# Graph neural network layers with adjacency aggregation and expert feed-forward blocks

A Trainium2 kernel in raw Bass, and a series of changes to it. Each change is traced through the code, then its result is given.

In `adjacency_phase` vector builds one-hot slots, tensor sums them into windows of 16 destination nodes in PSUM, scalar copies the windows into one of two halves of `ATB`, and sync stores each finished half as one of 25 row blocks of `adj`. In `aggregate` sync loads those blocks into five slots of `ATB`, tensor multiplies each with the high and low parts in `HL`, scalar scales the low part into `TMP`, and vector combines both into `c.R`. For the kind "mean" tensor then transposes each tile of `c.R` into PSUM banks 5 to 7, scalar copies out the high half-precision part, and vector takes the remainder as the low part. Other phases project, run dense layers and experts, and store `X`. Counting semaphores, some given an initial increment, order the engines and the DMAs.

## The inputs

The reference program's inputs, by name, type and shape:

~~~text
x: float32 [3125, 256]
src: int32 [50000]
dst: int32 [50000]
L0_gnn_W1l: float32 [512, 256]
L0_gnn_b1: float32 [512]
L0_gnn_W1r: float32 [512, 256]
L0_gnn_W2l: float32 [256, 512]
L0_gnn_b2: float32 [256]
L0_gnn_W2r: float32 [256, 512]
L0_ffn_Wg: float32 [256, 8]
L0_ffn_bg: float32 [8]
L0_ffn_W1: float32 [8, 256, 512]
L0_ffn_b1: float32 [8, 512]
L0_ffn_W2: float32 [8, 512, 256]
L0_ffn_b2: float32 [8, 256]
L1_gnn_weight: float32 [256, 256]
L1_gnn_bias: float32 [256]
L1_gnn_conv_w: float32 [2, 256, 256]
L1_gnn_conv_b: float32 [2, 256]
L1_ffn_gate_w: float32 [256, 8]
L1_ffn_gate_b: float32 [8]
L1_ffn_W1: float32 [8, 256, 512]
L1_ffn_b1: float32 [8, 512]
L1_ffn_W2: float32 [8, 512, 256]
L1_ffn_b2: float32 [8, 256]
~~~

## The kernel

This version passes the check below. Parts that the changes do not touch are left out, as marked.

~~~python
from contextlib import ExitStack
import numpy as np
import concourse.bass as bass
from concourse import mybir
from concourse.bass import ds
F32 = mybir.dt.float32
F16 = mybir.dt.float16
I32 = mybir.dt.int32
ALU = mybir.AluOpType
ACT = mybir.ActivationFunctionType
AX = mybir.AxisListType
ABSMAX = bass.bass_isa.ReduceOp.absmax
P = 128
N_NODES = 3125
N_EDGES = 50000
D = 256
KB = D // P
TILES = -(-N_NODES // P)
NP = TILES * P
TAIL = N_NODES - (TILES - 1) * P
U = 5
GROUPS = TILES // U
CHUNK = U * P
HALF = CHUNK // 2
ETILES = -(-N_EDGES // P)
ECOLS = 512
EPAD_DST = 4096
WIN = 16
WPB = P // WIN
WINDOWS = NP // WIN
WCOLS = TILES * WIN
HID = 512
HB = HID // P
E = 8
SLOTS = 4
ATCOLS = TILES * P
XS = 256.0
EXPO = 0x7F800000
GNNW = 4096 + 1536 + 32
class Scratch:
    def __init__(self, ap):
        self.ap, self.at = ap, 0
# ... lines 43 to 46 left out
class Core:
    def __init__(self, nc, ctx, dram):
# ... lines 49 to 105 left out
        self.PS = ctx.enter_context(nc.psum_tensor("psum", [P, 8, 512], F32))
    def sb(self, name, shape, dt):
        return self.ctx.enter_context(self.nc.sbuf_tensor(name, shape, dt))
    def sem(self, name):
        self.sems.append(self.nc.alloc_semaphore(name=name))
        return self.sems[-1]
# ... lines 112 to 116 left out
    def rows(self, t, j):
        return t[:, ds(j * D, D)]
    def cols(self, t, j):
        return t[:].rearrange("p (k n) -> p k n", k=KB)[:, :, ds(j * P, P)]
def setup_phase(c):
    nc, dram = c.nc, c.dram
    stage = c.ATB[:].bitcast(F32)
    words = Scratch(c.G[:])
    more = Scratch(c.HL[:].bitcast(F32))
# ... lines 126 to 134 left out
    KEY, CMB, MROW = c.KEY, c.CMB, c.MROW
# ... lines 136 to 139 left out
    with nc.Block() as block:
        @block.sync
        def _(sp):
            sp.wait_ge(zeroed, 3)
            full = (TILES - 1) * P
            for n, (t, name) in enumerate(((src, "src"), (dst, "dst"))):
                a = dram[name]
                sp.dma_start(t[:, 0:3, :], a[0:3 * P * P].rearrange("(c r e) -> r c e", c=3, r=P)).then_inc(ld_e, 16)
                at, whole = 3 * P * P, (N_EDGES - 3 * P * P) // P
                sp.dma_start(t[0:whole, 3, :], a[at:at + whole * P].rearrange("(r e) -> r e", e=P)).then_inc(ld_e, 16)
                at += whole * P
                sp.dma_start(t[whole:whole + 1, 3, 0:N_EDGES - at], a[at:].rearrange("(r e) -> r e", r=1)).then_inc(ld_e, 16)
            x3 = c.X[:].rearrange("p (t d) -> p t d", d=D)
            sp.dma_start(x3[:, 0:TILES - 1, :], dram["x"][0:full].rearrange("(t p) d -> p t d", p=P)).then_inc(ld_x, 16)
            sp.dma_start(x3[0:TAIL, TILES - 1, :], dram["x"][full:]).then_inc(ld_x, 16)
            sp.dma_start(stage[:, 0:GNNW], dram["gnn_w"]).then_inc(ld_w, 16)
            sp.dma_start(c.COLB[:], dram["col_bias"]).then_inc(ld_b, 16)
            for n, name in enumerate(("L0_gnn_b2", "conv_b0", "conv_b1")):
                sp.dma_start(c.ROWB[:, n, :], dram[name].partition_broadcast(P)).then_inc(ld_b, 16)
            for n, name in enumerate(("L0_ffn_bg", "L1_ffn_gate_b")):
                sp.dma_start(c.GATEB[:, n, :], dram[name].partition_broadcast(P)).then_inc(ld_b, 16)
            sp.dma_start(c.FB1[:], dram["ffn_b1"]).then_inc(ld_b, 16)
            for n, name in enumerate(("L0_ffn_b2", "L1_ffn_b2")):
                sp.dma_start(c.FB2[:, n, :], dram[name]).then_inc(ld_b, 16)
            sp.wait_ge(ld_x, 32)
            sp.wait_ge(dve, SETUP_META)
            sp.dma_start(dram["meta"].rearrange("(g p) -> p g", p=P), wint, allow_slow_non_contiguous=True).then_inc(meta_out, 16)
            sp.wait_ge(meta_out, 16)
            sp.dma_start(MROW, dram["meta"].rearrange("(a w) -> a w", a=1)).then_inc(meta_in, 16)
            sp.wait_ge(meta_in, 16)
        @block.gpsimd
        def _(pool_e):
            g = nc.gpsimd
            g.memset(c.ident[:], 0.0).then_inc(consts, 1)
            g.memset(ones[:], 1.0).then_inc(consts, 1)
            g.memset(c.EPSP[:], -0.5).then_inc(consts, 1)
            g.iota(c.IOTA[:], [[1, WCOLS]], base=0, channel_multiplier=0, allow_small_or_imprecise_dtypes=True).then_inc(consts, 1)
            g.iota(tidx[:], [[1, ECOLS]], base=0, channel_multiplier=0, allow_small_or_imprecise_dtypes=True).then_inc(consts, 1)
            g.iota(widx[:], [[P, 2]], base=0, channel_multiplier=1, allow_small_or_imprecise_dtypes=True).then_inc(consts, 1)
            g.iota(c.WNEG[:], [[-P, WINDOWS]], base=0, channel_multiplier=0, allow_small_or_imprecise_dtypes=True).then_inc(consts, 1)
            g.iota(c.EDIFF[:], [[1, E], [-1, E]], base=0, channel_multiplier=0, allow_small_or_imprecise_dtypes=True).then_inc(consts, 1)
            pool_e.wait_ge(consts, 8)
            g.affine_select(out=c.ident[:], in_=c.ident[:], compare_op=ALU.not_equal, fill=1.0, base=0,
                            pattern=[[-1, P]], channel_multiplier=1).then_inc(consts, 1)
            pool_e.wait_ge(dve, SETUP_MAX)
            g.partition_all_reduce(c.MXR[:, 0:9], c.MX[:, 0:9], P, ABSMAX).then_inc(pool, 1)
        @block.vector
        def _(v):
# ... lines 188 to 236 left out
            for g in range(2):
                step(nc.vector.scalar_tensor_tensor(fv[:, g, :], tidx[:], -float(ECOLS), inr[:, g, :], ALU.add, ALU.mult))
                step(nc.vector.scalar_tensor_tensor(ev[:, g, :], tidx[:], 1.0, inr[:, g, :], ALU.add, ALU.mult))
            v.wait_ge(dve, n[0])
            step(nc.vector.tensor_reduce(wst[:, 0, :], fv[:], AX.X, ALU.min))
            step(nc.vector.tensor_reduce(wst[:, 1, :], ev[:], AX.X, ALU.max))
            v.wait_ge(dve, n[0])
            step(nc.vector.tensor_scalar(wst[:, 2, :], wst[:, 0, :], float(ECOLS), None, ALU.add))
            step(nc.vector.tensor_scalar(wst[:, 3, :], wst[:, 1, :], 1.0, None, ALU.max))
            v.wait_ge(dve, n[0])
            step(nc.vector.scalar_tensor_tensor(wst[:, 4, :], wst[:, 3, :], -1.0, wst[:, 2, :], ALU.add, ALU.min))
            v.wait_ge(dve, n[0])
            step(nc.vector.tensor_tensor(wst[:, 5, :], wst[:, 3, :], wst[:, 4, :], ALU.subtract))
            v.wait_ge(dve, n[0])
            step(nc.vector.scalar_tensor_tensor(wst[:, 6, :], wst[:, 5, :], 1024.0, wst[:, 4, :], ALU.mult, ALU.add))
            v.wait_ge(dve, n[0])
            step(nc.vector.tensor_copy(wint, wst[:, 6, :]))
# ... lines 254 to 260 left out
            v.wait_ge(dve, n[0])
            step(nc.vector.scalar_tensor_tensor(c.MX[:, 9:10], c.MX[:, 0:1], 512.0, c.MX[:, 7:8], ALU.mult, ALU.add))
            step(nc.vector.scalar_tensor_tensor(c.MX[:, 10:11], c.MX[:, 2:3], 256.0, c.MX[:, 8:9], ALU.mult, ALU.add))
            v.wait_ge(dve, n[0])
            step(nc.vector.tensor_scalar(c.MX[:, 0:11], c.MX[:, 0:11], 1e-30, None, ALU.max))
            v.wait_ge(dve, n[0])
            step(nc.vector.tensor_scalar(c.SIG[:, 0:11].bitcast(I32), c.MX[:, 0:11].bitcast(I32), EXPO, EXPO, ALU.bitwise_and, ALU.bitwise_xor))
            step(nc.vector.tensor_scalar(c.PK[:, 0:11].bitcast(I32), c.MX[:, 0:11].bitcast(I32), EXPO, None, ALU.bitwise_and))
            v.wait_ge(dve, n[0])
# ... lines 270 to 280 left out
        def _(t):
            t.wait_ge(dve, SETUP_DIAG)
            for k in range(4):
                m = nc.tensor.transpose(c.PS[:, 0, k * P:(k + 1) * P], keyf[:, k, :], c.ident[:])
            m.then_inc(pe, 1)
            for k in range(4):
                m = nc.tensor.transpose(c.PS[:, 1, k * P:(k + 1) * P], cmbf[:, k, :], c.ident[:])
            m.then_inc(pe, 1)
            for k in range(8):
                m = nc.tensor.matmul(c.PS[:, 2 + k // 4, k % 4 * P:(k % 4 + 1) * P], ones, diag[:, k, :], start=True, stop=True)
            m.then_inc(pe, 1)
SETUP_MAX = 9
SETUP_DIAG = SETUP_MAX + 12 + 8
SETUP_META = SETUP_DIAG + 2 + 2 + 2 + 4 + 2 + 2 + 1 + 1 + 1 + 1
class Windows:
    def __init__(self, c, eng, tag):
        self.c, self.eng = c, eng
        self.ranges = [eng.alloc_register(f"{tag}_range{k}") for k in range(WPB)]
        self.tile, self.count, self.visited = (eng.alloc_register(f"{tag}_{x}") for x in ("tile", "count", "visited"))
        eng.reg_mov(self.visited, 0)
    def load(self, b):
        self.eng.load(self.ranges, self.c.MROW[0:1, ds(b * WPB, WPB)])
    def tiles(self, k):
        self.eng.reg_alu(self.tile, self.ranges[k], 1023, ALU.bitwise_and)
        self.eng.reg_alu(self.count, self.ranges[k], 10, ALU.logical_shift_right)
        return self.eng.snap(self.count, min_val=1, max_val=ETILES)
    def here(self):
        tile = self.eng.snap(self.tile, min_val=0, max_val=ETILES - 1)
        visited = self.eng.snap(self.visited, min_val=0, max_val=WINDOWS * ETILES)
        return tile, visited, visited & (SLOTS - 1)
    def next(self):
        self.eng.reg_add(self.tile, self.tile, 1)
        self.eng.reg_add(self.visited, self.visited, 1)
def adjacency_phase(c):
    nc = c.nc
    OHK, OHC, DEG, DTMP = c.OHK, c.OHC, c.DEG, c.DTMP
# ... lines 317 to 319 left out
    deg_full, deg_free = c.sem("degree_summed"), c.sem("degree_copied")
    stored = c.sem("block_stored")
    dv, pl = c.sem("degree_steps"), c.sem("degree_pow")
    with nc.Block() as block:
        @block.vector
        def _(v):
            walk = Windows(c, v, "dve")
            with v.Fori(0, TILES) as b:
                walk.load(b)
                for k in range(WPB):
                    wneg = c.WNEG[:, ds(b * WPB + k, 1)]
                    with v.Fori(0, walk.tiles(k)):
                        tile, visited, slot = walk.here()
                        v.wait_ge(hot_used, visited + 1)
                        nc.vector.tensor_scalar(OHC[:, ds(slot * WCOLS, WCOLS)], c.IOTAH[:], c.CMB[:, ds(tile, 1)], None, ALU.is_equal)
                        nc.vector.tensor_scalar(OHK[:, ds(slot * P, P)], c.IOTA[:, 0:P], c.KEY[:, ds(tile, 1)], wneg, ALU.subtract, ALU.is_equal).then_inc(hot, 1)
                        walk.next()
            v.wait_ge(deg_free, TILES + 1)
            nc.vector.tensor_scalar(DTMP[:], DEG[:], 1.0, None, ALU.max).then_inc(dv, 1)
            v.wait_ge(dv, 1)
            nc.vector.reciprocal(c.INV[:], DTMP[:]).then_inc(dv, 1)
            nc.vector.tensor_scalar(DEG[:], DEG[:], 1.0, None, ALU.add).then_inc(dv, 1)
        @block.tensor
        def _(t):
            t.sem_inc(hot_used, SLOTS)
            walk = Windows(c, t, "pe")
            with t.Fori(0, TILES) as b:
                walk.load(b)
                for k in range(WPB):
                    out = c.PS[:, k % 2, 0:WCOLS]
                    t.wait_ge(win_free, b * WPB + k + 1)
                    nc.tensor.matmul(out, c.ZERO[:], c.IOTAH[:], start=True, stop=False)
                    with t.Fori(0, walk.tiles(k)):
                        _, visited, slot = walk.here()
                        t.wait_ge(hot, visited + 1)
                        nc.tensor.matmul(out, OHK[:, ds(slot * P, P)], OHC[:, ds(slot * WCOLS, WCOLS)], start=False, stop=False).then_inc(hot_used, 1)
                        walk.next()
                    nc.tensor.matmul(out, c.ZERO[:], c.IOTAH[:], start=False, stop=True).then_inc(win_full, 1)
                t.wait_ge(win_free, b * WPB + WPB + 2)
                t.wait_ge(deg_free, b + 1)
                for s in range(TILES):
                    m = nc.tensor.matmul(c.PS[:, 2, 0:1], c.ATB[:, ds((b & 1) * ATCOLS + s * P, P)], c.ONE[:], start=(s == 0), stop=(s == TILES - 1))
                m.then_inc(deg_full, 1)
        @block.scalar
        def _(a):
            a.sem_inc(win_free, 2)
            a.sem_inc(deg_free, 1)
            with a.Fori(0, TILES) as b:
                for k in range(WPB):
                    a.wait_ge(win_full, b * WPB + k + 1)
                    half = c.ATB[:, ds((b & 1) * ATCOLS, ATCOLS)].rearrange("p (s d) -> p s d", d=P)
                    nc.scalar.copy(half[:, :, k * WIN:(k + 1) * WIN], c.PS[:, k % 2, 0:WCOLS].rearrange("p (s d) -> p s d", d=WIN)).then_inc(win_free, 1)
                a.wait_ge(deg_full, b + 1)
                nc.scalar.copy(DEG[:, ds(b, 1)], c.PS[:, 2, 0:1]).then_inc(deg_free, 1)
                a.wait_ge(stored, b * 16 + 1)
        @block.sync
        def _(sp):
            before, copied, row, half = (sp.alloc_register(f"store_{x}") for x in ("before", "copied", "row", "half"))
            sp.sem_inc(stored, 1)
            for register, first in ((before, 1), (copied, WPB + 2), (row, 0), (half, 0)):
                sp.reg_mov(register, first)
            with sp.Fori(0, TILES) as b:
                sp.wait_ge(stored, before)
                sp.wait_ge(win_free, copied)
                sp.dma_start(c.dram["adj"].rearrange("a p n -> (a p) n")[ds(sp.snap(row, min_val=0, max_val=(TILES - 1) * P), P)],
                             c.ATB[:, ds(sp.snap(half, min_val=0, max_val=ATCOLS), ATCOLS)]).then_inc(stored, 16)
                for register, add in ((before, 16), (copied, WPB), (row, P)):
                    sp.reg_add(register, register, add)
                sp.reg_alu(half, half, ATCOLS, ALU.bitwise_xor)
            sp.wait_ge(stored, TILES * 16 + 1)
        @block.gpsimd
        def _(g):
            g.wait_ge(dv, 3)
            nc.gpsimd.tensor_tensor(c.DINV[:], DEG[:], c.EPSP[:], ALU.pow).then_inc(pl, 1)
def turn(c, tag, source, dst_h, dst_l, nodes):
    nc = c.nc
    ST = c.ST
    V = c.STV
    stat, dv, pl = c.sem(f"{tag}_stats"), c.sem(f"{tag}_moments"), c.sem(f"{tag}_rsqrt")
    row, up, hi, lo = c.sem(f"{tag}_row"), c.sem(f"{tag}_turned"), c.sem(f"{tag}_hi"), c.sem(f"{tag}_lo")
    kept = c.sem(f"{tag}_kept")
    kept_hi = c.sem(f"{tag}_kept_hi")
    with nc.Block() as block:
        @block.vector
        def _(v):
            v.sem_inc(lo, U)
            if source == "norm":
                with v.Fori(0, TILES) as j:
                    nc.vector.bn_stats(ST[:, ds(j * 6, 6)], c.rows(c.X, j)).then_inc(stat, 1)
                v.wait_ge(stat, TILES)
                s = ST[:].rearrange("p (t s) -> p s t", s=6)
                nc.vector.tensor_tensor(V[:, 0, :], s[:, 1, :], s[:, 4, :], ALU.add).then_inc(dv, 1)
                nc.vector.tensor_tensor(V[:, 1, :], s[:, 1, :], s[:, 4, :], ALU.subtract).then_inc(dv, 1)
                nc.vector.tensor_tensor(V[:, 2, :], s[:, 2, :], s[:, 5, :], ALU.add).then_inc(dv, 1)
                v.wait_ge(dv, 3)
                nc.vector.tensor_scalar(V[:, 0, :], V[:, 0, :], 0.5, None, ALU.mult).then_inc(dv, 1)
                nc.vector.tensor_tensor(V[:, 1, :], V[:, 1, :], V[:, 1, :], ALU.mult).then_inc(dv, 1)
                nc.vector.tensor_scalar(V[:, 2, :], V[:, 2, :], 1.0 / D, 1e-5, ALU.mult, ALU.add).then_inc(dv, 1)
                v.wait_ge(dv, 6)
                nc.vector.scalar_tensor_tensor(V[:, 1, :], V[:, 1, :], 0.25, V[:, 2, :], ALU.mult, ALU.add).then_inc(dv, 1)
                v.wait_ge(pl, 1)
                nc.vector.tensor_scalar(V[:, 2, :], V[:, 3, :], XS, None, ALU.mult).then_inc(dv, 1)
                v.wait_ge(dv, 8)
            with v.Fori(0, GROUPS) as i:
                for u in range(U):
                    j = i * U + u
                    v.wait_ge(up, j + 1)
                    if nodes:
                        v.wait_ge(kept, j + 1)
                    if source == "norm":
                        nc.vector.tensor_scalar(c.R[:, u, :], c.rows(c.X, j), V[:, 0, ds(j, 1)], V[:, 2, ds(j, 1)], ALU.subtract, ALU.mult).then_inc(row, 1)
                    else:
                        nc.vector.tensor_scalar(c.R[:, u, :], c.rows(c.G, j), c.SCL[:, 0:1], None, ALU.mult).then_inc(row, 1)
                for u in range(U):
                    j = i * U + u
                    v.wait_ge(hi, j + 1)
                    nc.vector.tensor_tensor(c.cols(dst_l, j), c.PS[:, u, 0:D].rearrange("p (k n) -> p k n", k=KB), c.cols(dst_h, j), ALU.subtract).then_inc(lo, 1)
        @block.gpsimd
        def _(g):
            if source == "norm":
                g.wait_ge(dv, 7)
                nc.gpsimd.tensor_tensor(V[:, 3, :], V[:, 1, :], c.EPSP[:], ALU.pow).then_inc(pl, 1)
            if nodes:
                g.sem_inc(kept, U)
                with g.Fori(0, GROUPS) as i:
                    for u in range(U):
                        j = i * U + u
                        g.wait_ge(row, j + 1)
                        nc.gpsimd.tensor_copy(c.HL[:, ds(j * 2 * D, D)], c.R[:, u, :]).then_inc(kept_hi, 1)
                        g.wait_ge(kept_hi, j + 1)
                        nc.gpsimd.tensor_tensor(c.HL[:, ds(j * 2 * D + D, D)], c.R[:, u, :], c.HL[:, ds(j * 2 * D, D)], ALU.subtract).then_inc(kept, 1)
        @block.tensor
        def _(t):
            t.sem_inc(up, U)
            with t.Fori(0, GROUPS) as i:
                for u in range(U):
                    j = i * U + u
                    t.wait_ge(row, j + 1)
                    t.wait_ge(lo, j + 1)
                    nc.tensor.transpose(c.PS[:, u, 0:P], c.R[:, u, 0:P], c.ident[:])
                    nc.tensor.transpose(c.PS[:, u, P:D], c.R[:, u, P:D], c.ident[:]).then_inc(up, 1)
        @block.scalar
        def _(a):
            with a.Fori(0, GROUPS) as i:
                for u in range(U):
                    j = i * U + u
                    a.wait_ge(up, j + 1 + U)
                    nc.scalar.copy(c.cols(dst_h, j), c.PS[:, u, 0:D].rearrange("p (k n) -> p k n", k=KB)).then_inc(hi, 1)
def aggregate(c, tag, kind):
    nc = c.nc
    arrived = [c.sem(f"{tag}_block{u}") for u in range(U)]
    summed, low, row = c.sem(f"{tag}_summed"), c.sem(f"{tag}_low"), c.sem(f"{tag}_row")
    up, hi, lo = c.sem(f"{tag}_turned"), c.sem(f"{tag}_hi"), c.sem(f"{tag}_lo")
    used = c.sem(f"{tag}_row_used")
    looped = c.sem(f"{tag}_looped")
    biased = c.sem(f"{tag}_biased")
    conv = kind in ("conv", "last")
    with nc.Block() as block:
        def turn_tile(t, i, u):
            j = i * U + u
            t.wait_ge(row, j + 1 + U)
            t.wait_ge(lo, j + 1)
            bank = 5 + u % 3
            nc.tensor.transpose(c.PS[:, bank, 0:P], c.R[:, u, 0:P], c.ident[:])
            nc.tensor.transpose(c.PS[:, bank, P:D], c.R[:, u, P:D], c.ident[:]).then_inc(up, 1)
        def copy_hi(a, i, u):
            j = i * U + u
            a.wait_ge(up, j + 2)
            nc.scalar.copy(c.cols(c.MTh, j), c.PS[:, 5 + u % 3, 0:D].rearrange("p (k n) -> p k n", k=KB)).then_inc(hi, 1)
        def low_part(v, i, u):
            j = i * U + u
            v.wait_ge(hi, j + 1)
            nc.vector.tensor_tensor(c.cols(c.MTl, j), c.PS[:, 5 + u % 3, 0:D].rearrange("p (k n) -> p k n", k=KB), c.cols(c.MTh, j), ALU.subtract).then_inc(lo, 1)
        @block.sync
        def _(sp):
            for u in range(U):
                sp.dma_start(c.ATB[:, u * ATCOLS:(u + 1) * ATCOLS], c.dram["adj"][u]).then_inc(arrived[u], 16)
            with sp.Fori(1, GROUPS) as i:
                for u in range(U):
                    row, multiplied = sp.snap((i * U + u) * P), sp.snap(i * U + (u - U + 1))
                    sp.wait_ge(summed, multiplied)
                    sp.dma_start(c.ATB[:, u * ATCOLS:(u + 1) * ATCOLS], c.dram["adj"].rearrange("a p n -> (a p) n")[ds(row, P)]).then_inc(arrived[u], 16)
        @block.tensor
        def _(t):
            if kind == "mean":
                t.sem_inc(up, 1)
            with t.Fori(0, GROUPS) as i:
                for u in range(U):
                    j = i * U + u
                    t.wait_ge(arrived[u], i * 16 + 16)
                    t.wait_ge(row, j + 1)
                    for s in range(TILES):
                        m = nc.tensor.matmul(c.PS[:, u, :], c.ATB[:, u * ATCOLS + s * P:u * ATCOLS + (s + 1) * P],
                                             c.HL[:, s * 2 * D:(s + 1) * 2 * D], start=(s == 0), stop=(s == TILES - 1))
                    m.then_inc(summed, 1)
                    if kind == "mean" and u > 0:
                        turn_tile(t, i, u - 1)
                if kind == "mean":
                    turn_tile(t, i, U - 1)
        @block.scalar
        def _(a):
            with a.Fori(0, GROUPS) as i:
                for u in range(U):
                    j = i * U + u
                    a.wait_ge(summed, j + 1)
                    a.wait_ge(row, j + 1)
                    nc.scalar.mul(c.TMP[:, u, :], c.PS[:, u, D:2 * D], c.SCL[:, ds(j, 1)]).then_inc(low, 1)
                    if kind == "mean" and u > 0:
                        copy_hi(a, i, u - 1)
                if kind == "mean":
                    copy_hi(a, i, U - 1)
        @block.vector
        def _(v):
            v.sem_inc(row, U)
            if kind == "mean":
                v.sem_inc(lo, 2)
            if conv:
                v.sem_inc(used, U)
            with v.Fori(0, GROUPS) as i:
                for u in range(U):
                    j = i * U + u
                    v.wait_ge(low, j + 1)
                    if kind == "mean":
                        v.wait_ge(up, i * U + 1)
                    else:
                        v.wait_ge(used, j + 1)
                    nc.vector.scalar_tensor_tensor(c.R[:, u, :], c.PS[:, u, 0:D], c.SCL[:, ds(j, 1)], c.TMP[:, u, :], ALU.mult, ALU.add).then_inc(row, 1)
                    if conv:
                        v.wait_ge(row, j + 1 + U)
                        nc.vector.scalar_tensor_tensor(c.R[:, u, :], c.rows(c.G, j), c.DINV[:, ds(j, 1)], c.R[:, u, :], ALU.mult, ALU.add).then_inc(looped, 1)
                    if kind == "mean" and u > 0:
                        low_part(v, i, u - 1)
                if kind == "mean":
                    low_part(v, i, U - 1)
                if conv:
                    for u in range(U):
                        j = i * U + u
                        v.wait_ge(biased, j + 1)
                        if kind == "conv":
                            nc.vector.tensor_scalar(c.rows(c.G, j), c.R[:, u, :], 0.0, None, ALU.max).then_inc(used, 1)
                        else:
                            nc.vector.scalar_tensor_tensor(c.rows(c.X, j), c.R[:, u, :], 0.0, c.rows(c.X, j), ALU.max, ALU.add).then_inc(used, 1)
        @block.gpsimd
        def _(g):
            if kind == "mean":
                return
            if kind == "residual":
                g.sem_inc(used, U)
            with g.Fori(0, GROUPS) as i:
                for u in range(U):
                    j = i * U + u
                    if kind == "residual":
                        g.wait_ge(row, j + 1 + U)
                        nc.gpsimd.tensor_tensor(c.rows(c.X, j), c.rows(c.X, j), c.R[:, u, :], ALU.add).then_inc(used, 1)
                    else:
                        g.wait_ge(looped, j + 1)
                        nc.gpsimd.tensor_tensor(c.R[:, u, :], c.R[:, u, :], c.ROWB[:, 1 if kind == "conv" else 2, :], ALU.add).then_inc(biased, 1)
def pairs(wh, wl, xh, xl):
    return ((wh, xh), (wh, xl), (wl, xh))
def dense(c, tag, hb_count, operands, w, w2, w2_cols, act_scale, bias0, hid_scale, evac):
    nc = c.nc
    HT = c.HL[:].rearrange("p (a n) -> p a n", n=CHUNK)
    full, act, split = c.sem(f"{tag}_hidden"), c.sem(f"{tag}_relu"), c.sem(f"{tag}_split")
    out_full, out_free = c.sem(f"{tag}_out"), c.sem(f"{tag}_out_copied")
    split_hi = c.sem(f"{tag}_split_hi")
    ow = w2_cols
    def ht(i, part, hb, u):
        return c.HL[:, ds(((i & 1) * 8 + part * 4 + hb) * CHUNK + u * P, P)]
    with nc.Block() as block:
        @block.tensor
        def _(t):
            def first(i):
                for hb in range(hb_count):
                    t.wait_ge(act, i * hb_count + hb + 1)
                    for half in range(2):
                        out = c.PS[:, 2 * (hb % 2) + half, 0:HALF]
                        todo = []
                        for w0, xh, xl in operands:
                            for kb in range(KB):
                                a = w0 + kb * hb_count * P + hb * P
                                for wp, x in ((0, xh), (0, xl), (1, xh)):
                                    todo.append((w[:, wp, a:a + P], x[:, ds(i * CHUNK + (kb * NP + half * HALF), HALF)]))
                        for n, (l, r) in enumerate(todo):
                            m = nc.tensor.matmul(out, l, r, start=(n == 0), stop=(n == len(todo) - 1))
                    m.then_inc(full, 1)
            def second(i):
                t.wait_ge(split, i * hb_count + hb_count + 2)
                for u in range(U):
                    t.wait_ge(out_free, i * U + u + 1)
                    out = c.PS[:, 4 + u % 3, 0:ow]
                    n = 0
                    for hb in range(hb_count):
                        for hp, wp in ((0, 0), (1, 0), (0, 1)):
                            a = w2 + hb * ow
                            m = nc.tensor.matmul(out, ht(i, hp, hb, u), w[:, wp, a:a + ow], start=(n == 0), stop=(n == 3 * hb_count - 1))
                            n += 1
                    m.then_inc(out_full, 1)
            first(0)
            with t.Fori(1, GROUPS) as i:
                first(i)
                second(i - 1)
            second(GROUPS - 1)
        @block.scalar
        def _(a):
            a.sem_inc(act, 2)
            with a.Fori(0, GROUPS) as i:
                for hb in range(hb_count):
                    a.wait_ge(full, i * hb_count + hb + 1)
                    a.wait_ge(split, i * hb_count + hb + 1)
                    nc.scalar.activation(c.HF[:, hb % 2, :].rearrange("p (a n) -> p a n", a=2), c.PS[:, 2 * (hb % 2):2 * (hb % 2) + 2, 0:HALF], ACT.Relu,
                                         bias=c.COLB[:, bias0 + hb:bias0 + hb + 1], scale=act_scale).then_inc(act, 1)
        @block.vector
        def _(v):
            v.sem_inc(split, 2)
            v.sem_inc(out_free, 2)
            def splits(i):
                for hb in range(hb_count):
                    v.wait_ge(act, i * hb_count + hb + 3)
                    h = c.HL[:, ds(((i & 1) * 8 + hb) * CHUNK, CHUNK)]
                    l = c.HL[:, ds(((i & 1) * 8 + 4 + hb) * CHUNK, CHUNK)]
                    nc.vector.tensor_scalar(h, c.HF[:, hb % 2, :], hid_scale, None, ALU.mult).then_inc(split_hi, 1)
                    v.wait_ge(split_hi, i * hb_count + hb + 1)
                    nc.vector.scalar_tensor_tensor(l, c.HF[:, hb % 2, :], hid_scale, h, ALU.mult, ALU.subtract).then_inc(split, 1)
            def outs(i):
                for u in range(U):
                    v.wait_ge(out_full, i * U + u + 1)
                    evac(nc.vector, i * U + u, c.PS[:, 4 + u % 3, 0:ow]).then_inc(out_free, 1)
            splits(0)
            with v.Fori(1, GROUPS) as i:
                splits(i)
                outs(i - 1)
            outs(GROUPS - 1)
def scale_rows(c, tag, factors, split):
    nc = c.nc
    dv, pl = c.sem(f"{tag}_steps"), c.sem(f"{tag}_max")
    with nc.Block() as block:
        @block.vector
        def _(v):
            nc.vector.tensor_reduce(c.MX[:, 11:12], c.G[:], AX.X, ALU.max, apply_absolute_value=True).then_inc(dv, 1)
            v.wait_ge(pl, 1)
            nc.vector.tensor_scalar(c.MX[:, 11:12], c.MXR[:, 11:12], 1e-30, None, ALU.max).then_inc(dv, 1)
            v.wait_ge(dv, 2)
            nc.vector.tensor_scalar(c.SIG[:, 11:12].bitcast(I32), c.MX[:, 11:12].bitcast(I32), EXPO, EXPO, ALU.bitwise_and, ALU.bitwise_xor).then_inc(dv, 1)
            nc.vector.tensor_scalar(c.PK[:, 11:12].bitcast(I32), c.MX[:, 11:12].bitcast(I32), EXPO, None, ALU.bitwise_and).then_inc(dv, 1)
            v.wait_ge(dv, 4)
            if split:
                nc.vector.tensor_scalar(c.SIG[:, 11:12], c.SIG[:, 11:12], 8192.0, None, ALU.mult).then_inc(dv, 1)
                nc.vector.tensor_scalar(c.SCL[:], factors[:], c.PK[:, 11:12], 2.0 ** -14, ALU.mult, ALU.mult).then_inc(dv, 1)
                v.wait_ge(dv, 5)
                hl = c.HL[:].rearrange("p (t d) -> p t d", d=2 * D)
                g3 = c.G[:].rearrange("p (t d) -> p t d", d=D)
                nc.vector.tensor_scalar(hl[:, :, 0:D], g3, c.SIG[:, 11:12], None, ALU.mult).then_inc(dv, 1)
                v.wait_ge(dv, 7)
                nc.vector.scalar_tensor_tensor(hl[:, :, D:2 * D], g3, c.SIG[:, 11:12], hl[:, :, 0:D], ALU.mult, ALU.subtract).then_inc(dv, 1)
            else:
                nc.vector.tensor_scalar(c.SCL[:, 0:1], c.SIG[:, 11:12], 8192.0, None, ALU.mult).then_inc(dv, 1)
                nc.vector.tensor_scalar(c.SCL[:, 1:2], c.PK[:, 11:12], 2.0 ** -14, None, ALU.mult).then_inc(dv, 1)
        @block.gpsimd
        def _(g):
            g.wait_ge(dv, 1)
            nc.gpsimd.partition_all_reduce(c.MXR[:, 11:12], c.MX[:, 11:12], P, ABSMAX).then_inc(pl, 1)
# ... lines 681 to 685 left out
        def _(v):
            for n, op in enumerate(ops):
                if n:
                    v.wait_ge(dv, n)
                op(nc.vector).then_inc(dv, 1)
def project(c, tag, w0, factor):
    nc = c.nc
    full, free = c.sem(f"{tag}_out"), c.sem(f"{tag}_copied")
    with nc.Block() as block:
        @block.tensor
        def _(t):
            with t.Fori(0, GROUPS) as i:
                for u in range(U):
                    j = i * U + u
                    t.wait_ge(free, j + 1)
                    n = 0
                    for kb in range(KB):
                        for x, wp in ((c.XTh, 0), (c.XTl, 0), (c.XTh, 1)):
                            m = nc.tensor.matmul(c.PS[:, u, 0:D], x[:, ds(j * P + kb * NP, P)], c.G1W[:, wp, w0 + kb * D:w0 + (kb + 1) * D],
                                                 start=(n == 0), stop=(n == 3 * KB - 1))
                            n += 1
                    m.then_inc(full, 1)
        @block.scalar
        def _(a):
            a.sem_inc(free, U)
            with a.Fori(0, GROUPS) as i:
                for u in range(U):
                    j = i * U + u
                    a.wait_ge(full, j + 1)
                    nc.scalar.mul(c.rows(c.G, j), c.PS[:, u, 0:D], factor[:, ds(j, 1)]).then_inc(free, 1)
def experts(c, tag, layer, softmax):
    nc = c.nc
    stage = c.ATB[:].bitcast(F32)
    STG = stage[:, 0:4096]
    W = c.ATB[:, 8192:16384]
    HT = c.G[:].bitcast(F16)
    S, CW, CMP, RANK, MEX, CWK = c.SG, c.CW, c.CMP, c.RANK, c.MEX, c.CWK
    CWT, CWR, EK, EM, EMR = c.CWT, c.CWR, c.EK, c.EM, c.EMR
    PS = c.PS
# ... lines 725 to 731 left out
    with nc.Block() as block:
        @block.sync
        def _(sp):
            for e in range(2):
                sp.dma_start(STG[:, e * 2048:(e + 1) * 2048], c.dram[f"ffn_w{layer}"][e]).then_inc(staged[e], 16)
            with sp.Fori(1, E // 2) as i:
                for s in range(2):
                    row, used = sp.snap((i * 2 + s) * P), sp.snap(i * 2 + (s - 1))
                    sp.wait_ge(wsplit, used)
                    sp.dma_start(STG[:, s * 2048:(s + 1) * 2048], c.dram[f"ffn_w{layer}"].rearrange("a p n -> (a p) n")[ds(row, P)]).then_inc(staged[s], 16)
        @block.gpsimd
        def _(g):
            for e in range(E):
                g.wait_ge(mx, 3 * e + 3)
                nc.gpsimd.partition_all_reduce(EMR[:], EM[:], P, ABSMAX).then_inc(mxr, 1)
        @block.tensor
        def _(t):
            with t.Fori(0, TILES) as j:
# ... lines 750 to 755 left out
                m.then_inc(gate_full, 1)
            t.sem_inc(cw_up, U)
            with t.Fori(0, GROUPS) as i:
                for u in range(U):
# ... lines 760 to 765 left out
                    nc.tensor.matmul(PS[:, u % 3, 0:D], CWT[:, u, :], c.FB2[:, layer, :], start=True, stop=True).then_inc(b2_full, 1)
            def first(n, e, ch):
                t.wait_ge(wsplit, e + 1)
                for hb in range(HB):
                    t.wait_ge(act, n * HB + hb + 1)
                    for half in range(2):
                        k = 0
                        for kb in range(KB):
                            for wp, x in ((0, c.XTh), (0, c.XTl), (1, c.XTh)):
                                m = nc.tensor.matmul(PS[:, 2 * (hb % 2) + half, 0:HALF], W[:, ds((e & 1) * 4096 + (wp * 2048 + kb * HID + hb * P), P)],
                                                     x[:, ds(ch * CHUNK + (kb * NP + half * HALF), HALF)], start=(k == 0), stop=(k == 3 * KB - 1))
                                k += 1
                    m.then_inc(full, 1)
# ... lines 779 to 789 left out
            t.wait_ge(b2_free, TILES + 2)
            first(0, 0, 0)
            with t.Fori(1, E * GROUPS) as n:
                first(n, t.snap(n // GROUPS), t.snap(n % GROUPS))
                second(n - 1, t.snap((n - 1) // GROUPS))
            second(E * GROUPS - 1, E - 1)
        @block.scalar
        def _(a):
            if softmax:
                a.wait_ge(gv, 4)
                nc.scalar.activation(S[:], S[:], ACT.Exp).then_inc(ga, 1)
            a.sem_inc(act, 2)
            a.sem_inc(cw_in, 1)
            with a.Fori(0, GROUPS) as i:
                for u in range(U):
                    j = i * U + u
                    a.wait_ge(cw_up, j + 1 + U)
                    nc.scalar.copy(CWT[:, u, :], PS[0:E, 6, 0:P]).then_inc(cw_in, 1)
            nc.scalar.preload_act_table(ACT.Gelu)
            with a.Fori(0, E) as e:
                a.wait_ge(bits, e * 2 + 2)
                with a.Fori(0, GROUPS) as ch:
                    n = e * GROUPS + ch
                    for hb in range(HB):
                        a.wait_ge(full, n * HB + hb + 1)
                        a.wait_ge(split, n * HB + hb + 1)
                        nc.scalar.activation(c.HF[:, hb % 2, :].rearrange("p (a n) -> p a n", a=2), PS[:, 2 * (hb % 2):2 * (hb % 2) + 2, 0:HALF], ACT.Gelu,
                                             bias=c.FB1[:, layer, ds(e * HB + hb, 1)], scale=EK[:, 0, ds(e, 1)]).then_inc(act, 1)
        @block.vector
        def _(v):
# ... lines 820 to 852 left out
            with v.Fori(0, GROUPS) as i:
# ... lines 854 to 856 left out
                for u in range(U):
                    j = i * U + u
                    v.wait_ge(b2_full, j + 1)
                    nc.vector.tensor_tensor(c.rows(c.X, j), PS[:, u % 3, 0:D], c.rows(c.X, j), ALU.add).then_inc(b2_free, 1)
            def maxima(e, s, turn_no):
                v.wait_ge(staged[s], turn_no * 16 + 16)
                nc.vector.tensor_reduce(EM[:, 0:2], STG[:, s * 2048:(s + 1) * 2048].rearrange("p (a n) -> p a n", a=2), AX.X, ALU.max, apply_absolute_value=True).then_inc(mx, 1)
                nc.vector.tensor_reduce(EM[:, 2:3], c.FB1[:, layer, ds(e * HB, HB)], AX.X, ALU.max, apply_absolute_value=True).then_inc(mx, 2)
            def scales(e, s):
                v.wait_ge(mxr, e + 1)
                q = lambda k: es_base(e) + k
                nc.vector.tensor_scalar(EM[:, 0:2], EMR[:, 0:2], 1e-30, None, ALU.max).then_inc(es, 1)
                nc.vector.scalar_tensor_tensor(EM[:, 2:3], EMR[:, 0:1], 256.0, EMR[:, 2:3], ALU.mult, ALU.add).then_inc(es, 1)
                v.wait_ge(es, q(2))
                nc.vector.tensor_scalar(EM[:, 2:3], EM[:, 2:3], 1e-30, None, ALU.max).then_inc(es, 1)
                v.wait_ge(es, q(3))
                nc.vector.tensor_scalar(c.ESIG[:].bitcast(I32), EM[:].bitcast(I32), EXPO, EXPO, ALU.bitwise_and, ALU.bitwise_xor).then_inc(es, 1)
                nc.vector.tensor_scalar(c.EPK[:].bitcast(I32), EM[:].bitcast(I32), EXPO, None, ALU.bitwise_and).then_inc(es, 1)
                v.wait_ge(es, q(5))
# ... lines 876 to 891 left out
            def es_base(e):
                return e * 11
# ... lines 894 to 901 left out
            def outs(m, ch):
                for u in range(U):
                    v.wait_ge(out_full, m * U + u + 1)
                    x = c.X[:, ds(ch * (U * D) + u * D, D)]
                    nc.vector.scalar_tensor_tensor(x, PS[:, 4 + u % 3, 0:D], CWK[:, ds(m * U + u, 1)], x, ALU.mult, ALU.add).then_inc(out_free, 1)
            def expert(e, s, more, turn_no, lead):
                if more:
# ... lines 909 to 925 left out
def store_phase(c):
    nc = c.nc
    done = c.sem("out_stored")
    with nc.Block() as block:
        @block.sync
        def _(sp):
            full = (TILES - 1) * P
            x3 = c.X[:].rearrange("p (t d) -> p t d", d=D)
            sp.dma_start(c.dram["out"][0:full].rearrange("(t p) d -> p t d", p=P), x3[:, 0:TILES - 1, :]).then_inc(done, 16)
            sp.dma_start(c.dram["out"][full:], x3[0:TAIL, TILES - 1, :]).then_inc(done, 16)
            sp.wait_ge(done, 32)
def build_program(nc, dram):
    with ExitStack() as ctx:
        c = Core(nc, ctx, dram)
# ... lines 940 to 951 left out
        def sage_out(v, j, ps):
            v.tensor_scalar(c.rows(c.G, j), ps[:, 0:D], cols(c.FAC, 1), None, mul)
            return v.scalar_tensor_tensor(c.rows(c.X, j), ps[:, D:2 * D], cols(c.FAC, 1), c.rows(c.X, j), mul, ALU.add)
# ... lines 955 to 966 left out
        def conv_out(v, j, ps):
            return v.tensor_scalar(c.rows(c.G, j), ps, c.FAC[:, ds(j + 2, 1)], None, mul)
# ... lines 969 to 984 left out
def kernel(x, src, dst, L0_gnn_W1l, L0_gnn_b1, L0_gnn_W1r, L0_gnn_W2l, L0_gnn_b2, L0_gnn_W2r, L0_ffn_Wg, L0_ffn_bg,
# ... lines 986 to 989 left out
    def blocks(w):
        w = np.asarray(w)
        return w.reshape(-1, P, w.shape[1]).transpose(1, 0, 2).reshape(P, -1)
    def column(b):
        return np.asarray(b).reshape(-1, P).T
# ... lines 995 to 1011 left out
    dram = {k[3:]: nc.dram_tensor(k, a.shape, mybir.dt.from_np(a.dtype), kind="ExternalInput").ap() for k, a in arrays.items()}
    dram["adj"] = nc.dram_tensor("adjacency", (TILES, P, ATCOLS), F16).ap()
    dram["meta"] = nc.dram_tensor("window_ranges", (2 * P,), I32).ap()
    dram["out"] = nc.dram_tensor("out", (N_NODES, D), F32, kind="ExternalOutput").ap()
# ... lines 1016 to 1019 left out
~~~

## The check

Each version is built for the chip and then run in the instruction-level simulator with its race detector on. The run must end, and the outputs must be finite and agree with the reference within bounds. A version can fail by a data race (a PSUM bank conflict among them), a semaphore race, a deadlock, NaN or inf, wrong values, a read of memory that it has not written, or a refusal by the build. The simulator fills memory that was never written with NaN and refuses most reads of bytes that still belong to an earlier tile.

## Change 1, to the kernel above

~~~diff
--- before.py
+++ after.py
@@ -371,22 +371,14 @@
                     nc.scalar.copy(half[:, :, k * WIN:(k + 1) * WIN], c.PS[:, k % 2, 0:WCOLS].rearrange("p (s d) -> p s d", d=WIN)).then_inc(win_free, 1)
                 a.wait_ge(deg_full, b + 1)
                 nc.scalar.copy(DEG[:, ds(b, 1)], c.PS[:, 2, 0:1]).then_inc(deg_free, 1)
-                a.wait_ge(stored, b * 16 + 1)
+                a.wait_ge(stored, b * 16)
         @block.sync
         def _(sp):
-            before, copied, row, half = (sp.alloc_register(f"store_{x}") for x in ("before", "copied", "row", "half"))
-            sp.sem_inc(stored, 1)
-            for register, first in ((before, 1), (copied, WPB + 2), (row, 0), (half, 0)):
-                sp.reg_mov(register, first)
             with sp.Fori(0, TILES) as b:
-                sp.wait_ge(stored, before)
+                half, copied, row = sp.snap((b & 1) * ATCOLS), sp.snap(b * WPB + WPB + 2), sp.snap(b * P)
                 sp.wait_ge(win_free, copied)
-                sp.dma_start(c.dram["adj"].rearrange("a p n -> (a p) n")[ds(sp.snap(row, min_val=0, max_val=(TILES - 1) * P), P)],
-                             c.ATB[:, ds(sp.snap(half, min_val=0, max_val=ATCOLS), ATCOLS)]).then_inc(stored, 16)
-                for register, add in ((before, 16), (copied, WPB), (row, P)):
-                    sp.reg_add(register, register, add)
-                sp.reg_alu(half, half, ATCOLS, ALU.bitwise_xor)
-            sp.wait_ge(stored, TILES * 16 + 1)
+                sp.dma_start(c.dram["adj"].rearrange("a p n -> (a p) n")[ds(row, P)], c.ATB[:, ds(half, ATCOLS)]).then_inc(stored, 16)
+            sp.wait_ge(stored, TILES * 16)
         @block.gpsimd
         def _(g):
             g.wait_ge(dv, 3)
@@ -484,7 +476,7 @@
             nc.tensor.transpose(c.PS[:, bank, P:D], c.R[:, u, P:D], c.ident[:]).then_inc(up, 1)
         def copy_hi(a, i, u):
             j = i * U + u
-            a.wait_ge(up, j + 2)
+            a.wait_ge(up, j + 1)
             nc.scalar.copy(c.cols(c.MTh, j), c.PS[:, 5 + u % 3, 0:D].rearrange("p (k n) -> p k n", k=KB)).then_inc(hi, 1)
         def low_part(v, i, u):
             j = i * U + u
@@ -501,8 +493,6 @@
                     sp.dma_start(c.ATB[:, u * ATCOLS:(u + 1) * ATCOLS], c.dram["adj"].rearrange("a p n -> (a p) n")[ds(row, P)]).then_inc(arrived[u], 16)
         @block.tensor
         def _(t):
-            if kind == "mean":
-                t.sem_inc(up, 1)
             with t.Fori(0, GROUPS) as i:
                 for u in range(U):
                     j = i * U + u
@@ -540,7 +530,7 @@
                     j = i * U + u
                     v.wait_ge(low, j + 1)
                     if kind == "mean":
-                        v.wait_ge(up, i * U + 1)
+                        v.wait_ge(up, i * U)
                     else:
                         v.wait_ge(used, j + 1)
                     nc.vector.scalar_tensor_tensor(c.R[:, u, :], c.PS[:, u, 0:D], c.SCL[:, ds(j, 1)], c.TMP[:, u, :], ALU.mult, ALU.add).then_inc(row, 1)
~~~

The change removes the initial increments of `stored` and `up`, lowers their thresholds by one, and rewrites the store loop in `adjacency_phase` with snapped loop expressions and no wait on `stored` before each DMA. Two things are to be checked: whether `stored` at `b * 16` proves that the `ATB` half scalar overwrites next has been stored, and whether `up` at `j + 1` proves tile j's transposes finished before `copy_hi`.

Scalar's last line in iteration b is `a.wait_ge(stored, b * 16)`, and iteration b + 1 refills the half that store b - 1 reads. Sync holds store b only with `sp.wait_ge(win_free, copied)`. `win_free` starts at 2 and gains 8 per block, so store 1 is issued at 18, whether or not store 0 has completed.

Each store covers 128 partitions, and each of 16 DMA engines adds 1 to `stored` when its share has landed. The Trainium skill, "DMA: Bandwidth & Descriptors", states that two transfers in flight on one semaphore can fill each other's count. At b = 1 scalar waits for 16. Fifteen increments of store 0 and one of store 1 reach it, and iteration 2 then overwrites half 0 while store 0 still reads it.

In `turn_tile` the second transpose carries `.then_inc(up, 1)`, tiles run from 0 to 24, and `up` starts at 0. Matmuls finish in program order, so `up` at `j + 1` covers both transposes of tile j. That place holds; the wait on `stored` is ambiguous.

Verdict: it fails with a semaphore race.

Result: the version failed with a semaphore race.

~~~text
SemaphoreRace: Activation (I-1362) waits for semaphore $117 block_stored >= 16, which can be met by SP (I-1390) (incremented it to 16) and also by SP (I-1390) (incremented it to 32): on hardware the wait may pass after either.
~~~

## Change 2, to the kernel above

~~~diff
--- before.py
+++ after.py
@@ -484,7 +484,7 @@
             nc.tensor.transpose(c.PS[:, bank, P:D], c.R[:, u, P:D], c.ident[:]).then_inc(up, 1)
         def copy_hi(a, i, u):
             j = i * U + u
-            a.wait_ge(up, j + 2)
+            a.wait_ge(up, j + 1)
             nc.scalar.copy(c.cols(c.MTh, j), c.PS[:, 5 + u % 3, 0:D].rearrange("p (k n) -> p k n", k=KB)).then_inc(hi, 1)
         def low_part(v, i, u):
             j = i * U + u
@@ -540,7 +540,7 @@
                     j = i * U + u
                     v.wait_ge(low, j + 1)
                     if kind == "mean":
-                        v.wait_ge(up, i * U + 1)
+                        v.wait_ge(up, i * U)
                     else:
                         v.wait_ge(used, j + 1)
                     nc.vector.scalar_tensor_tensor(c.R[:, u, :], c.PS[:, u, 0:D], c.SCL[:, ds(j, 1)], c.TMP[:, u, :], ALU.mult, ALU.add).then_inc(row, 1)
~~~

The change lowers by one the thresholds on `up` in `copy_hi` and in the vector loop of `aggregate`, and leaves the tensor engine's initial increment of `up` as it was. Two things are to be checked: whether every transpose reading `c.R` has finished before vector rewrites it in the next group, and whether `copy_hi` reads its `PS` bank only after both of tile j's transposes have finished.

Before its wait on `up`, vector runs `v.wait_ge(low, j + 1)`. For tile 5, the first of group 1, `low` at 6 comes from scalar's multiply after `summed` reached 6. Tensor issues the matmuls of tile 5 after `turn_tile(t, i, U - 1)` of group 0, and matmuls, transposes included, finish in program order. So every transpose of group 0 has read `c.R` before vector rewrites it, although `up` at 5 itself proves only four tiles. The first place holds.

`t.sem_inc(up, 1)` is still there, so `up` is 1 before any transpose. For tile 0 `copy_hi` waits for `j + 1` = 1, which that increment alone meets. Scalar calls it after the multiply of tile 1, which waited for `summed` at 2, and tensor issues the transposes of tile 0 only after the matmul that makes `summed` 2. The transposes also wait for `row` at 6. Nothing therefore orders scalar's read of `c.PS[:, 5 + u % 3, 0:D]`, bank 5, after tensor's two writes there: a PSUM bank shared by two engines with no order.

Verdict: it fails with a data race.

Result: the version failed with a data race.

~~~text
PsumBankConflict: PSUM bank conflict (core 0): Activation READ(psum) and the earlier PE WRITE(psum) both use PSUM bank 5, partitions 0-31, and nothing orders them: the earlier instruction is PE instruction #1731 and engine Activation is only synchronized with PE instructions through #1729. Two engines may not access one 2048-byte PSUM bank within the same 32-partition quadrant at the same time, reads included and whether or not their bytes overlap (here partitions 0-127 on PE and 0-127 on Activation): the bank is one single-ported RAM per partition and the hardware does not arbitrate. On trn2 the NEFF runs to completion and NRT reports TRAINIUM_NC_ERROR_TYPE_PSUM_COLLISION (NRT_EXEC_COMPLETED_WITH_ERR, code 1004), a colliding read can return corrupted data and a colliding Activation or DVE write is mostly dropped; measured for every pairing of a PE write, an Activation read or write and a DVE read or write in one block, clean across quadrants and across banks. Order the two with a semaphore wait, or put them on different banks. (neuron-cc's scheduler fences such pairs, in a pass concourse does not run; Tile serializes the accesses to each PSUM bank.)
[cut]
~~~

## Change 3, to the kernel above

~~~diff
--- before.py
+++ after.py
@@ -386,7 +386,7 @@
                 for register, add in ((before, 16), (copied, WPB), (row, P)):
                     sp.reg_add(register, register, add)
                 sp.reg_alu(half, half, ATCOLS, ALU.bitwise_xor)
-            sp.wait_ge(stored, TILES * 16 + 1)
+            sp.wait_ge(stored, TILES * 16)
         @block.gpsimd
         def _(g):
             g.wait_ge(dv, 3)
~~~

The change lowers the sync engine's last wait on `stored` in `adjacency_phase` from `TILES * 16 + 1` to `TILES * 16`, and leaves the initial increment and the other waits as they were. Two things are to be checked: whether the last wait covers every increment of the final store to `adj`, and whether later writes to `ATB` and reads of `adj` are ordered after that store.

`sp.sem_inc(stored, 1)` starts the count at 1, and each of 25 stores adds 16, so the full count is 401. Sync issues the last store, b = 24, after `sp.wait_ge(stored, before)` with `before` at 1 + 24 * 16 = 385. That store covers 128 partitions and is split over 16 DMA engines, each of which adds 1 when its own share has landed. From 385 the count reaches 400 after fifteen of them, and `TILES * 16` is 400. The last wait can pass while the sixteenth share is still moving, so it does not cover the final store.

Scalar's last wait, `b * 16 + 1` at b = 24, and the last `before` both stand at 385 and cover 24 stores. Store 24 reads half 0 of `ATB`, columns 0 to 3199, and writes row block 24 of `adj`. `aggregate` loads into those columns for u = 0 and reads that row block in its last group. Issue order on the sync queue is not completion order, so with the shortened wait no wait on `stored` places either after the whole store.

Verdict: it fails with a semaphore race.

Result: the version failed with a semaphore race.

~~~text
SemaphoreRace: SP (I-1407) waits for semaphore $117 block_stored >= 400, which can be met part-way through SP (I-1392) (incremented it to 401): on hardware the wait may pass before all of it has landed.
~~~

## Change 4, to the kernel above

~~~diff
--- before.py
+++ after.py
@@ -484,7 +484,7 @@
             nc.tensor.transpose(c.PS[:, bank, P:D], c.R[:, u, P:D], c.ident[:]).then_inc(up, 1)
         def copy_hi(a, i, u):
             j = i * U + u
-            a.wait_ge(up, j + 2)
+            a.wait_ge(up, j + 1)
             nc.scalar.copy(c.cols(c.MTh, j), c.PS[:, 5 + u % 3, 0:D].rearrange("p (k n) -> p k n", k=KB)).then_inc(hi, 1)
         def low_part(v, i, u):
             j = i * U + u
@@ -501,8 +501,6 @@
                     sp.dma_start(c.ATB[:, u * ATCOLS:(u + 1) * ATCOLS], c.dram["adj"].rearrange("a p n -> (a p) n")[ds(row, P)]).then_inc(arrived[u], 16)
         @block.tensor
         def _(t):
-            if kind == "mean":
-                t.sem_inc(up, 1)
             with t.Fori(0, GROUPS) as i:
                 for u in range(U):
                     j = i * U + u
@@ -540,7 +538,7 @@
                     j = i * U + u
                     v.wait_ge(low, j + 1)
                     if kind == "mean":
-                        v.wait_ge(up, i * U + 1)
+                        v.wait_ge(up, i * U)
                     else:
                         v.wait_ge(used, j + 1)
                     nc.vector.scalar_tensor_tensor(c.R[:, u, :], c.PS[:, u, 0:D], c.SCL[:, ds(j, 1)], c.TMP[:, u, :], ALU.mult, ALU.add).then_inc(row, 1)
~~~

The change removes the tensor engine's initial increment of `up` in `aggregate` and lowers by one the thresholds in `copy_hi` and in the vector loop. Two things are to be checked: whether `up` at `j + 1` is reached only after both of tile j's transposes have finished, and whether `up` at `i * U` means that all earlier groups' transposes have read `c.R` before vector rewrites it.

`turn_tile` writes two transposes of tile j into bank `5 + u % 3` and puts `.then_inc(up, 1)` on the second alone. Inside a group, tile u - 1 is turned after the matmuls of tile u, and tile 4 at the group's end, so j runs from 0 to 24 in order. `up` starts at 0 and becomes j + 1 with the second transpose of tile j. The Trainium skill, "TensorE: Matmul & The Clock Gate", states that matmuls start and finish in program order, and a transpose is a matmul there, so the first one has finished too. `copy_hi` reads a finished bank.

Vector waits for `up` at `i * U`. In group 0 this is 0, and no earlier group has filled `c.R`. In group 1 it is 5, reached by the second transpose of tile 4, when all five slots of group 0 have been read; in group 4 it is 20. Each rewrite of `c.R[:, u, :]` follows its transposes. The largest wait is 25, in `copy_hi` for tile 24, and 25 increments arrive.

Verdict: it passes the check.

Result: the version passed the check.

## Change 5, on top of change 4

~~~diff
--- before.py
+++ after.py
@@ -371,12 +371,11 @@
                     nc.scalar.copy(half[:, :, k * WIN:(k + 1) * WIN], c.PS[:, k % 2, 0:WCOLS].rearrange("p (s d) -> p s d", d=WIN)).then_inc(win_free, 1)
                 a.wait_ge(deg_full, b + 1)
                 nc.scalar.copy(DEG[:, ds(b, 1)], c.PS[:, 2, 0:1]).then_inc(deg_free, 1)
-                a.wait_ge(stored, b * 16 + 1)
+                a.wait_ge(stored, b * 16)
         @block.sync
         def _(sp):
             before, copied, row, half = (sp.alloc_register(f"store_{x}") for x in ("before", "copied", "row", "half"))
-            sp.sem_inc(stored, 1)
-            for register, first in ((before, 1), (copied, WPB + 2), (row, 0), (half, 0)):
+            for register, first in ((before, 0), (copied, WPB + 2), (row, 0), (half, 0)):
                 sp.reg_mov(register, first)
             with sp.Fori(0, TILES) as b:
                 sp.wait_ge(stored, before)
@@ -386,7 +385,7 @@
                 for register, add in ((before, 16), (copied, WPB), (row, P)):
                     sp.reg_add(register, register, add)
                 sp.reg_alu(half, half, ATCOLS, ALU.bitwise_xor)
-            sp.wait_ge(stored, TILES * 16 + 1)
+            sp.wait_ge(stored, TILES * 16)
         @block.gpsimd
         def _(g):
             g.wait_ge(dv, 3)
~~~

The change removes the sync engine's initial increment of `stored` in `adjacency_phase` and lowers by one the thresholds in the scalar loop, the `before` register and the last sync wait. Two things are to be checked: whether scalar's wait at `b * 16` means the `ATB` half it refills next has been stored, and whether `before` still holds each store until every earlier one has completed.

Scalar ends iteration b with `a.wait_ge(stored, b * 16)` and in iteration b + 1 refills the half of parity (b + 1) & 1, the one store b - 1 read. `stored` now starts at 0, and each store covers 128 partitions. By the Trainium skill, "DMA: Bandwidth & Descriptors", 16 engines each add 1 after their own data, so a full 16 per store means it has landed. At b = 1 scalar needs 16, all of store 0, before it refills half 0. At b = 0 the wait is for 0, and no store has read half 1 yet. Since the count must come from stores 0 to b - 1 alone, the place rests on `before`.

`before` starts at 0 and grows by 16, so store b is issued only at `stored` >= 16 * b. Store 1 waits for 16, which store 0 alone can supply; store 24 waits for 384. One store is in flight at a time, and no later increment can stand in for an earlier one. The last wait, `TILES * 16` = 400, equals the 25 * 16 increments, so it is complete and reachable.

Verdict: it passes the check.

Result: the version passed the check.
